# A change to a kernel

A Trainium2 kernel in Tile for eight cores. Each change is traced through the code before it is run; then its result is given, and at the end why.

## The inputs

From the reference program:

~~~python
kernel_name = 'mk_decoder_postln_d1_seqx_r4_422b66'
~~~

The reference program's inputs, by name, type and shape, before any split over the cores:

~~~text
x: bfloat16 [16, 128, 1024]
ctx_4096: bfloat16 [16, 128, 1024]
L0_attn_W_in: bfloat16 [4096, 1024]
L0_attn_conv_w: bfloat16 [2048, 4]
L0_attn_conv_b: bfloat16 [2048]
L0_attn_W_x: bfloat16 [96, 2048]
L0_attn_W_dt: bfloat16 [2048, 64]
L0_attn_b_dt: bfloat16 [2048]
L0_attn_A_log: bfloat16 [2048, 16]
L0_attn_D: bfloat16 [2048]
L0_attn_W_out: bfloat16 [1024, 2048]
L0_xattn_Wq: bfloat16 [512, 128]
L0_xattn_Wk: bfloat16 [512, 128]
L0_xattn_Wv: bfloat16 [512, 128]
L0_xattn_Wo: bfloat16 [128, 512]
L0_xattn_bo: bfloat16 [128]
L0_xattn_g: bfloat16 [1, 128, 1]
L0_ffn_router_w: bfloat16 [4, 1024]
L0_ffn_A: bfloat16 [4, 16, 1024]
L0_ffn_B: bfloat16 [4, 1024, 16]
~~~

## The kernel

This version passes the check below.

~~~python
import contextlib
import math
import concourse.bass as bass
import concourse.tile as tile
from concourse import mybir
from concourse.masks import make_identity
from concourse.kernels.custom_comms.operand import get_peer_info
from concourse.libnrt import ArmIdentity
BF = mybir.dt.bfloat16
F32 = mybir.dt.float32
ACT = mybir.ActivationFunctionType
ALU = mybir.AluOpType
AX = mybir.AxisListType
P = 128
H = 1024
DIN = 2048
KT = 16
N = 16
R = 64
NB = 2
HB = 8
def input_shard_spec():
    r = ("core_a", "core_b", "hbm")
    return {"x": (r, None, None), "ctx_4096": (r, None, None)}
def kernel(tc, ins, outs):
    nc = tc.nc
    pe, dve, act, pool, sp = nc.tensor, nc.vector, nc.scalar, nc.gpsimd, nc.sync
    with (
        tc.sbuf_pool(name="const", bufs=1) as cp,
        tc.psum_pool(name="psum", bufs=1) as pp,
    ):
        def st(shape, dt, name, tag=None, bufs=1):
            return cp.tile(shape, dt, name=name, tag=tag or name, bufs=bufs)
        def ps(tag, name, dt=F32, bufs=2):
            w = 512 if dt == F32 else 1024
            return pp.tile([P, w], dt, name=name, tag=tag, bufs=bufs)
        TAGS = {"pb": 2, "y": 1, "f": 1, "wo": 4}
        rot = {"any": [["pb", "wo", "f", "wo", "pb", "wo", "y", "wo"], 0],
               "pro": [["wo", "pb", "wo", "f", "wo", "pb", "wo"], 0],
               "fill": [["wo", "f", "wo", "wo", "wo"], 0],
               "f": [["f"], 0]}
        def rps(which, name, dt=F32):
            lst, k = rot[which]
            rot[which][1] += 1
            t = lst[k % len(lst)]
            return ps(t, name, dt, TAGS[t])
        E = mybir.EngineType
        ms = contextlib.ExitStack()
        ms.enter_context(tc.manual_schedule(engines={E.PE, E.DVE, E.Activation, E.Pool}))
        xT = st([P, HB, 256], BF, "xT")
        WkT = st([P, 1, 512], BF, "WkT")
        WqT = st([P, 1, 512], BF, "WqT")
        WoT = st([P, 4, P], BF, "WoT")
        ctxTt = st([P, NB, HB, P], BF, "ctxTt")
        ctxT = [ctxTt[:, b] for b in range(NB)]
        wxT = st([P, KT, 96], BF, "wxT")
        ctx = st([P, NB, H], BF, "ctx")
        wv = st([P, 4, P], BF, "wv")
        smallw = st([16, 6 * P], BF, "smallw")
        alog = st([16, P, N], BF, "alog", "dB")
        wdt = st([P, KT, R], BF, "wdt")
        wdtT = st([R + 1, DIN], BF, "wdtT")
        bo = st([P, 1], BF, "bo")
        gg = st([P, 1], BF, "gg")
        wbx = [st([P, HB, 1024], BF, f"wbx{i}", "win", 4) for i in range(2)]
        wbg = [st([P, HB, 1024], BF, f"wbg{i}", "win", 4) for i in range(2)]
        win = [wbx[i // 2][:, :, (i % 2) * 512:(i % 2) * 512 + 512] for i in range(4)]
        wing = [wbg[i // 2][:, :, (i % 2) * 512:(i % 2) * 512 + 512] for i in range(4)]
        x_in = ins["x"]
        W_in = ins["L0_attn_W_in"]
        tr = sp.dma_start_transpose
        act.dma_start(out=ctx[:], in_=ins["ctx_4096"][:, :, :].rearrange("b c n -> c b n"))
        act.dma_start(out=smallw[:, 0:512], in_=ins["L0_attn_conv_w"][:, :].rearrange("(k p) j -> k (p j)", p=P))
        act.dma_start(out=smallw[:, 512:640], in_=ins["L0_attn_conv_b"][:].rearrange("(k p) -> k p", p=P))
        act.dma_start(out=smallw[:, 640:768], in_=ins["L0_attn_D"][:].rearrange("(k p) -> k p", p=P))
        act.dma_start(out=alog[:], in_=ins["L0_attn_A_log"][:, :].rearrange("(k p) n -> k p n", p=P))
        act.dma_start(out=wdtT[R:R + 1, :], in_=ins["L0_attn_b_dt"][:].rearrange("(o d) -> o d", o=1))
        tr(out=WkT[:], in_=ins["L0_xattn_Wk"][:, :])
        tr(out=xT[:], in_=x_in[:, :, :].rearrange("b t h -> (b t) h"))
        for i in range(2):
            tr(out=wbx[0][:, :, i * 256:(i + 1) * 256], in_=W_in[i * 256:(i + 1) * 256, :])
        for i in range(1, 4):
            tr(out=win[i], in_=W_in[i * 512:(i + 1) * 512, :])
            if i == 1:
                tr(out=wxT[:], in_=ins["L0_attn_W_x"][:, :])
        sp.dma_start(out=wdt[:], in_=ins["L0_attn_W_dt"][:, :].rearrange("(k p) r -> p k r", p=P))
        for i in range(4):
            tr(out=wing[i], in_=W_in[DIN + i * 512:DIN + (i + 1) * 512, :])
            if i == 0:
                tr(out=WoT[:], in_=ins["L0_xattn_Wo"][:, :])
                for b in range(NB):
                    tr(out=ctxT[b], in_=ins["ctx_4096"][b, :, :])
                sp.dma_start(out=wv[:], in_=ins["L0_xattn_Wv"][:, :].rearrange("(k p) c -> p k c", p=P))
                sp.dma_start(out=bo[:], in_=ins["L0_xattn_bo"][:].rearrange("(o u) -> o u", u=1))
                sp.dma_start(out=gg[:], in_=ins["L0_xattn_g"][:, :, :].rearrange("a c u -> c (a u)"))
        tr(out=WqT[:], in_=ins["L0_xattn_Wq"][:, :])
        ident = st([P, P], BF, "ident")
        make_identity(nc, ident[:])
        ones = st([P, P], BF, "ones")
        dve.memset(ones[:], 1.0)
        c_mh = st([P, 8], F32, "c_mh")
        dve.memset(c_mh[:], -0.5)
        c_eps = st([P, 1], F32, "c_eps")
        dve.memset(c_eps[:], 1e-5)
        xpads = [st([P, 2, NB, P + 3], BF, f"xpad{i}") for i in range(3)]
        for i in range(3):
            dve.memset(xpads[i][:, :, :, 0:3], 0.0)
        onehot = st([32, 32, P], BF, "onehot", "kh")
        dve.memset(onehot[:], 0.0)
        pool.affine_select(out=onehot[:], in_=onehot[:], compare_op=ALU.not_equal, fill=1.0, base=0, pattern=[[-1, 32], [0, P]], channel_multiplier=1)
        hsel = st([P, 4, 8], BF, "hsel")
        dve.memset(hsel[:], 0.0)
        for k in range(4):
            for j in range(2):
                dve.memset(hsel[64 * j:64 * j + 64, k, 2 * k + j:2 * k + j + 1], 1.0)
        hselT = st([8, 512], BF, "hselT")
        nhselT = st([8, 512], BF, "nhselT")
        trilt = st([P, 4, 4], F32, "trilt")
        dve.memset(trilt[:], 0.0)
        for e in range(1, 4):
            dve.memset(trilt[:, e, 0:e], 1.0)
        NA = 2
        a_buf = [st([P, NB, N, P], BF, f"abuf{i}") for i in range(NA)]
        for i in range(NA):
            dve.memset(a_buf[i][:, :, :, 0:1], 0.0)
        tsT = st([R + 1, NB, P], BF, "tsT")
        dve.memset(tsT[R:R + 1, :, :], 1.0)
        mx2 = st([P, NB, 4, 2], F32, "mx2")
        kq = [(b, k, hf) for b in range(NB) for k in range(4) for hf in range(2)]
        def kmax():
            if kq:
                b, k, hf = kq.pop(0)
                pk = rps("pro", "kps")
                pe.matmul(pk[:], WkT[:, 0, k * P:(k + 1) * P], ctx[:, b, hf * 512:(hf + 1) * 512], start=True, stop=True)
                dve.tensor_reduce(mx2[:, b, k, hf:hf + 1], pk[:], AX.X, ALU.max)
        for _ in range(3):
            kmax()
        cvec = st([P, 6, KT], F32, "cvec")
        pt = rps("pro", "cvps", BF)
        for j in range(4):
            pe.transpose(pt[:, j * KT:(j + 1) * KT], smallw[:, 0:512].rearrange("k (p j) -> k j p", j=4)[:, j, :], ident[0:16, 0:16])
        for j in range(2):
            pe.transpose(pt[:, (4 + j) * KT:(5 + j) * KT], smallw[:, 512 + j * P:512 + (j + 1) * P], ident[0:16, 0:16])
        dve.tensor_copy(cvec[:].rearrange("p a b -> p (a b)"), pt[:, 0:6 * KT])
        for _ in range(4):
            kmax()
        nA = st([P, KT, N], F32, "nA")
        def neg_a():
            pt = rps("pro", "alps", BF)
            for n in range(N):
                pe.transpose(pt[:, n * KT:(n + 1) * KT], alog[:, :, n], ident[0:16, 0:16])
            act.activation(nA[:].rearrange("p k n -> p n k"), pt[:, 0:N * KT].rearrange("p (n k) -> p n k", n=N), ACT.Exp)
            act.preload_act_table_set("silu_and_others")
        u = st([P, KT, NB, P], BF, "u")
        cvd_t = st([P, 2, 2, 4, P], BF, "cvd_t", "gh")
        acc_t = st([P, 2, 2, NB, P], F32, "acc_t", "Cb")
        pssm = ps("y", "pssm", F32, 1)
        Dd = st([P, KT, P], BF, "Dd")
        convd = {}
        for s_ in range(1, 8, 2):
            convd[s_] = cvd_t[:, (s_ // 2) % 2]
        def build_convd(s_):
            for j in range(2):
                for jj in range(4):
                    pool.tensor_scalar(convd[s_][:, j, jj, :], ident[:], cvec[:, jj, 2 * s_ + j:2 * s_ + j + 1], None, ALU.mult)
        build_convd(1)
        build_convd(3)
        def ssm_mm(kt):
            for b in range(NB):
                pe.matmul(pssm[:, b * 96:(b + 1) * 96], u[:, kt, b, :], wxT[:, kt, :], start=(kt == 0 and b == 0), stop=(kt == KT - 1), skip_group_check=True)
        def in_proj(s_):
            pi = rps("pro", "inps")
            for j in range(2):
                kt = 2 * s_ + j
                for hb in range(HB):
                    pe.matmul(pi[:, j * 256:(j + 1) * 256], win[kt // 4][:, hb, (kt % 4) * P:(kt % 4 + 1) * P], xT[:, hb, :], start=(hb == 0), stop=(hb == HB - 1))
            act.activation(xpads[s_ % 3][:, :, :, 3:], pi[:].rearrange("p (k b t) -> p k b t", k=2, b=NB), ACT.Copy)
        def conv(s_):
            xpad = xpads[s_ % 3]
            if s_ % 2:
                pc = rps("pro", "cvps2")
                for j in range(2):
                    for jj in range(4):
                        pe.matmul(pc[:, j * 256:(j + 1) * 256], convd[s_][:, j, jj, :], xpad[:, j, :, jj:jj + P], start=(jj == 0), stop=(jj == 3))
                srcs = [pc[:, j * 256:(j + 1) * 256].rearrange("p (b t) -> p b t", b=NB) for j in range(2)]
                if s_ + 4 < 8:
                    build_convd(s_ + 4)
            else:
                acc = acc_t[:, (s_ // 2) % 2]
                for j in range(2):
                    kt = 2 * s_ + j
                    dve.tensor_scalar(acc[:, j], xpad[:, j, :, 0:P], cvec[:, 0, kt:kt + 1], None, ALU.mult)
                    for jj in range(1, 4):
                        dve.scalar_tensor_tensor(acc[:, j], xpad[:, j, :, jj:jj + P], cvec[:, jj, kt:kt + 1], acc[:, j], ALU.mult, ALU.add)
                srcs = [acc[:, j] for j in range(2)]
            for j in range(2):
                kt = 2 * s_ + j
                act.activation(u[:, kt, :, :], srcs[j], ACT.Silu, bias=cvec[:, 4, kt:kt + 1])
        def wdt_tr(g4):
            pt = rps("pro", "wdtps", BF)
            for j in range(8):
                pe.transpose(pt[0:R, j * P:(j + 1) * P], wdt[:, g4 * 8 + j, :], ident[:])
            dve.tensor_copy(wdtT[0:R, g4 * 1024:(g4 + 1) * 1024], pt[0:R, :])
        for s_ in range(8):
            in_proj(s_)
            if s_ == 0:
                neg_a()
            if s_ >= 1:
                conv(s_ - 1)
            kmax()
            if s_ == 2:
                kmax()
            if s_ >= 3:
                ssm_mm(2 * s_ - 6)
                ssm_mm(2 * s_ - 5)
        ssm_mm(10)
        ssm_mm(11)
        conv(7)
        act.preload_act_table_set("softplus")
        wdt_tr(0)
        ssm_mm(12)
        ssm_mm(13)
        wdt_tr(1)
        ssm_mm(14)
        ssm_mm(15)
        pool.tensor_scalar(nA[:], nA[:], -1.0, None, ALU.mult)
        for kt in range(KT):
            pool.tensor_scalar(Dd[:, kt, :], ident[:], cvec[:, 5, kt:kt + 1], None, ALU.mult)
        ssm = st([P, NB, 96], F32, "ssm")
        dve.tensor_copy(ssm[:].rearrange("p b c -> p (b c)"), pssm[:, 0:192])
        sq = st([P, NB, 96], F32, "sq")
        dve.tensor_tensor(sq[:], ssm[:], ssm[:], ALU.mult)
        ssq = st([P, 3, NB], F32, "ssq")
        rms = st([P, 3, NB], F32, "rms")
        dve.tensor_reduce(ssq[:, 0, :], sq[:, :, 0:R], AX.X, ALU.add)
        dve.tensor_scalar(ssq[:, 0, :], ssq[:, 0, :], 1.0 / R, 1e-6, ALU.mult, ALU.add)
        pool.tensor_tensor(rms[:, 0, :], ssq[:, 0, :], c_mh[:, 0:2], ALU.pow)
        dve.tensor_reduce(ssq[:, 1:3, :].rearrange("p a b -> p b a"), sq[:, :, R:96].rearrange("p b (a n) -> p b a n", a=2), AX.X, ALU.add)
        dve.tensor_scalar(ssq[:, 1:3, :], ssq[:, 1:3, :], 1.0 / N, 1e-6, ALU.mult, ALU.add)
        pool.tensor_tensor(rms[:, 1:3, :].rearrange("p a b -> p (a b)"), ssq[:, 1:3, :].rearrange("p a b -> p (a b)"), c_mh[:, 0:4], ALU.pow)
        tsn = st([P, NB, R], BF, "tsn")
        Bf = st([P, NB, N], BF, "Bf")
        Cf = st([P, NB, N], BF, "Cf")
        for b in range(NB):
            dve.tensor_scalar(tsn[:, b, :], ssm[:, b, 0:R], rms[:, 0, b:b + 1], None, ALU.mult)
        pt = rps("pro", "tsps", BF)
        for b in range(NB):
            pe.transpose(pt[0:R, b * P:(b + 1) * P], tsn[:, b, :], ident[:])
        dve.tensor_copy(tsT[0:R, :, :].rearrange("p b t -> p (b t)"), pt[0:R, 0:256])
        for b in range(NB):
            dve.tensor_scalar(Cf[:, b, :], ssm[:, b, R + N:96], rms[:, 2, b:b + 1], None, ALU.mult)
        for b in range(NB):
            dve.tensor_scalar(Bf[:, b, :], ssm[:, b, R:R + N], rms[:, 1, b:b + 1], None, ALU.mult)
        dt = st([P, KT, NB, P], BF, "dt")
        dtuT = {}
        dtu = [st([P, 2, NB, P], BF, f"dtu{k2}", "dtu", 8) for k2 in range(KT // 2)]
        Cb = st([P, NB, N, P], BF, "Cb")
        dB = st([P, NB, N, P], BF, "dB")
        CT = st([32, P], BF, "CT")
        def dt_part(k2):
            pd = rps("pro", "dtps")
            for j in range(2):
                kt = 2 * k2 + j
                pe.matmul(pd[:, j * 256:(j + 1) * 256], wdtT[:, kt * P:(kt + 1) * P], tsT[:].rearrange("p b t -> p (b t)"), start=True, stop=True)
            act.activation(dt[:, 2 * k2:2 * k2 + 2, :, :].rearrange("p k b t -> p (k b t)"), pd[:], ACT.Softplus)
        def dtu_mul(k2, eng):
            eng.tensor_tensor(dtu[k2][:], dt[:, 2 * k2:2 * k2 + 2, :, :], u[:, 2 * k2:2 * k2 + 2, :, :], ALU.mult)
        def dtu_tr(k2, eng, which="fill"):
            pt = rps(which, "dtuTps", BF)
            for b in range(NB):
                for j in range(2):
                    pe.transpose(pt[:, (b * 2 + j) * P:(b * 2 + j + 1) * P], dtu[k2][:, j, b, :], ident[:])
            dtuT[k2] = st([P, NB, 256], BF, f"dtuT{k2}", "dtuT", 3)
            o, i = dtuT[k2][:], pt[:, 0:512].rearrange("p (b d) -> p b d", b=2)
            if eng is act:
                act.activation(o, i, ACT.Copy)
            else:
                eng.tensor_copy(o, i)
        def build_dB(b, q):
            qs = slice(4 * q, 4 * q + 4)
            dve.tensor_tensor(dB[:, b, qs, :], ident[:].unsqueeze(1).to_broadcast([P, 4, P]), Bf[:, b, qs].unsqueeze(2).to_broadcast([P, 4, P]), ALU.mult)
        def build_Cb(b, q, eng):
            pc = rps("fill", "cbps")
            for n in range(4):
                pe.matmul(pc[:, n * P:(n + 1) * P], onehot[:, b * N + 4 * q + n, :], CT[:], start=True, stop=True)
            o = Cb[:, b, 4 * q:4 * q + 4, :].rearrange("p n t -> p (n t)")
            if eng is act:
                act.activation(o, pc[:], ACT.Copy)
            else:
                eng.tensor_copy(o, pc[:])
        def do_a(kt, n):
            act.activation(a_buf[kt % NA][:, :, n, 1:P], dt[:, kt, :, 1:P], ACT.Exp, scale=nA[:, kt, n:n + 1])
        dt_part(0)
        pt = rps("pro", "CTps", BF)
        pe.transpose(pt[0:32, 0:P], Cf[:].rearrange("p b n -> p (b n)"), ident[:])
        dve.tensor_copy(CT[:], pt[0:32, 0:P])
        dtu_mul(0, dve)
        build_dB(0, 0)
        for k2 in range(1, 8):
            dt_part(k2)
            if k2 == 3:
                dtu_tr(0, dve, "pro")
                build_dB(0, 1)
                build_dB(1, 0)
            if k2 < 7:
                dtu_mul(k2, pool)
        act.preload_act_table_set("exp_and_others")
        for n in range(4):
            do_a(0, n)
        build_Cb(0, 0, dve)
        build_dB(1, 1)
        for n in range(4, 8):
            do_a(0, n)
        build_Cb(0, 1, dve)
        early = {
            0: [lambda: build_Cb(1, 0, act), lambda: build_Cb(1, 1, act)],
            1: [lambda: build_dB(0, 2), lambda: build_Cb(0, 2, act)],
            2: [lambda: build_dB(0, 3), lambda: build_Cb(0, 3, dve)],
            3: [lambda: build_dB(1, 2), lambda: build_Cb(1, 2, act)],
            4: [lambda: build_dB(1, 3), lambda: build_Cb(1, 3, act)],
            5: [lambda: dtu_mul(7, dve)],
        }
        gth = {}
        gh = st([P, KT, NB, P], BF, "gh")
        MT = [st([P, 4, P], BF, f"MT{b}") for b in range(NB)]
        W2 = st([P, 8, P], BF, "W2")
        rAT = st([P, HB, 68], BF, "rAT")
        BTt = st([P, H], BF, "BT", "wxT")
        BT = BTt[0:R, :]
        gsc = st([P, 1], F32, "gsc")
        bog = st([P, 1], F32, "bog")
        bof = st([P, 1], F32, "bof")
        rA = st([P, H], BF, "rA", "wdt")
        Bn = st([P, HB, 4, 16], BF, "Bn")
        sp.dma_start(out=rA[0:64, :], in_=ins["L0_ffn_A"][:, :, :].rearrange("e r d -> (e r) d"))
        sp.dma_start(out=rA[64:68, :], in_=ins["L0_ffn_router_w"][:, :])
        for e in range(4):
            sp.dma_start(out=Bn[:, :, e, :], in_=ins["L0_ffn_B"][e, :, :].rearrange("(k p) r -> p k r", p=P))
        woutT = [st([P, KT, 512], BF, f"woutT{i}", "win", 4) for i in range(2)]
        for i in range(2):
            tr(out=woutT[i][:], in_=ins["L0_attn_W_out"][i * 512:(i + 1) * 512, :])
        def gate(k2):
            box = []
            def part(z):
                j, hh = z // 2, z % 2
                if z == 0:
                    box.append(rps("fill", "gtps"))
                pi = box[0]
                kt = 2 * k2 + j
                for hb in range(hh * 4, hh * 4 + 4):
                    pe.matmul(pi[:, j * 256:(j + 1) * 256], wing[kt // 4][:, hb, (kt % 4) * P:(kt % 4 + 1) * P], xT[:, hb, :], start=(hb == 0), stop=(hb == HB - 1))
                if z == 3:
                    act.activation(gh[:, 2 * k2:2 * k2 + 2, :, :].rearrange("p k b t -> p (k b t)"), pi[:], ACT.Copy, scale=0.5)
            return [lambda z=z: part(z) for z in range(4)]
        def gtanh(k2):
            gth[k2] = st([P, 512], BF, f"gth{k2}", "gth", 2)
            act.activation(gth[k2][:], gh[:, 2 * k2:2 * k2 + 2, :, :].rearrange("p k b t -> p (k b t)"), ACT.Tanh)
        def f_w2(o2_):
            pw = rps("fill", "w2ps")
            for k in range(4):
                pe.matmul(pw[:, k * P:(k + 1) * P], wv[o2_ * 64:o2_ * 64 + 64, k, :], WoT[o2_ * 64:o2_ * 64 + 64, k, :], start=True, stop=True)
            act.activation(W2[:].rearrange("p (k o) c -> p o k c", o=2)[:, o2_], pw[:].rearrange("p (k c) -> p k c", k=4), ACT.Copy)
        def f_misc():
            dve.tensor_scalar(gsc[:], gg[:], math.sqrt(128.0), None, ALU.mult)
            dve.tensor_tensor(bog[:], bo[:], gsc[:], ALU.mult)
            dve.tensor_copy(bof[:], bo[:])
            pt = rps("fill", "hselps", BF)
            for k in range(4):
                pe.transpose(pt[0:8, k * P:(k + 1) * P], hsel[:, k, :], ident[:])
            act.activation(hselT[:], pt[0:8, 0:512], ACT.Copy)
            act.activation(nhselT[:], pt[0:8, 0:512], ACT.Copy, scale=-1.0)
        def f_rA():
            pt = rps("f", "rAps", BF)
            for hb in range(HB):
                pe.transpose(pt[:, hb * 68:(hb + 1) * 68], rA[0:68, hb * P:(hb + 1) * P], ident[0:68, 0:68])
            act.activation(rAT[:].rearrange("p a b -> p (a b)"), pt[:, 0:HB * 68], ACT.Copy)
        def f_BT():
            pt = rps("f", "BTps", BF)
            for hb in range(HB):
                pe.transpose(pt[0:R, hb * P:(hb + 1) * P], Bn[:, hb, :, :].rearrange("p e r -> p (e r)"), ident[:])
            act.activation(BT, pt[0:R, :], ACT.Copy, scale=4.0)
        def ctx_items(b, wh):
            mxb = st([P, 4], BF, f"mxb{b}")
            nmx = st([1, 512], BF, f"nmx{b}", "nmx", 1)
            kh = st([P, HB, 512], BF, f"kh{b}", "kh")
            G = st([P, 512], BF, f"G{b}", "smallw", 1)
            rks = st([P, 4], F32, f"rks{b}")
            def f0():
                dve.tensor_tensor(mxb[:], mx2[:, b, :, 0], mx2[:, b, :, 1], ALU.max)
                pt = rps(wh, "mxps", BF)
                for k in range(4):
                    pe.transpose(pt[0:1, k * P:(k + 1) * P], mxb[:, k:k + 1], ident[:])
                act.activation(nmx[:], pt[0:1, 0:512], ACT.Copy, scale=-1.0)
            def f1(t8):
                pk = rps(wh, "khps")
                pe.matmul(pk[:], ctx[:, b, t8 * P:(t8 + 1) * P], WkT[:, 0, :], start=True, stop=False)
                pe.matmul(pk[:], ones[0:1, :], nmx[:], start=False, stop=True)
                act.activation(kh[:, t8, :], pk[:], ACT.Exp)
            box = []
            def f2(hh):
                if hh == 0:
                    box.append(rps(wh, "gps"))
                for t8 in range(hh * 4, hh * 4 + 4):
                    pe.matmul(box[0][:], ctxT[b][:, t8, :], kh[:, t8, :], start=(t8 == 0), stop=(t8 == 7))
                if hh == 1:
                    act.activation(G[:], box[0][:], ACT.Copy)
            def f3():
                pks = rps(wh, "ksps")
                for k in range(4):
                    for t8 in range(8):
                        pe.matmul(pks[:, k:k + 1], kh[:, t8, k * P:(k + 1) * P], ones[:, 0:1], start=(t8 == 0), stop=(t8 == 7))
                dve.reciprocal(rks[:], pks[:, 0:4])
                dve.tensor_scalar(rks[:], rks[:], 64 ** -0.5, None, ALU.mult)
            def f4():
                pm = rps(wh, "mps")
                for h in range(8):
                    k, o = h // 2, (h % 2) * 64
                    pe.matmul(pm[o:o + 64, k * P:(k + 1) * P], G[:, h * 64:(h + 1) * 64], W2[:, h, :], start=True, stop=True)
                for k in range(4):
                    act.activation(MT[b][:, k, :], pm[:, k * P:(k + 1) * P], ACT.Copy, scale=rks[:, k:k + 1])
            return [f0] + [(lambda t8=t8: f1(t8)) for t8 in range(8)] + [lambda: f2(0), lambda: f2(1), f3, f4]
        WO0 = 66
        ev = []
        for k2 in range(1, 8):
            ev.append((16 * k2 - 9, lambda k2=k2: dtu_tr(k2, act, "fill" if k2 < 5 else "f")))
        for k2 in range(8):
            for z, f in enumerate(gate(k2)):
                ev.append((5 + 7 * k2 + 1.75 * z, f))
            ev.append((16 * k2 + 11.5, lambda k2=k2: gtanh(k2)))
        for i_, f in enumerate([lambda: f_w2(0), lambda: f_w2(1), f_misc] + ctx_items(0, "fill")):
            ev.append((11 + 3 * i_, f))
        for i_, f in enumerate(ctx_items(1, "f") + [f_rA, f_BT]):
            ev.append((WO0 + 4 + 3.4 * i_ - (1.7 if i_ == 10 else 0), f))
        ev.sort(key=lambda z: z[0])
        yg = gh
        NU = KT * 8
        LAG = 5
        def unit(i):
            kt, w = i // 8, i % 8
            p, z = w // 2, w % 2
            hf, b = (p // 2, p % 2) if kt < KT - 1 else (p % 2, p // 2)
            return kt, hf, b, 2 * hf + z
        pbt, hct, wo = {}, {}, []
        ybank = ps("y", "ybank", F32, 1)
        xtok = st([P, NB, H], BF, "xtok", "wdtT")
        def do_b(i):
            kt, hf, b, q = unit(i)
            pbt[i] = ps("pb", "pbps", F32, 2)
            pe.matmul(pbt[i][:], dtuT[kt // 2][:, b, (kt % 2) * P:(kt % 2 + 1) * P], dB[:, b, 4 * q:4 * q + 4, :], start=True, stop=True)
        hbox = []
        def do_scan(i):
            kt, hf, b, q = unit(i)
            if i % 2 == 0:
                hbox.append(st([P, 1024], BF, "h", "h", 3))
            h = hbox[-1]
            z = i % 2
            dve.tensor_tensor_scan(h[:, z * 512:(z + 1) * 512], a_buf[kt % NA][:, b, 4 * q:4 * q + 4, :].rearrange("p n t -> p (n t)"), pbt.pop(i)[:], 0.0, ALU.mult, ALU.add)
            if z == 1:
                hc = st([P, 1024], BF, "hc", "hc", 4)
                if i >= NU - 4:
                    for zz in range(2):
                        dve.tensor_tensor(hc[:, zz * 512:(zz + 1) * 512], h[:, zz * 512:(zz + 1) * 512], Cb[:, b, 8 * hf + 4 * zz:8 * hf + 4 * zz + 4, :].rearrange("p n t -> p (n t)"), ALU.mult)
                else:
                    pool.tensor_tensor(hc[:], h[:], Cb[:, b, 8 * hf:8 * hf + 8, :].rearrange("p n t -> p (n t)"), ALU.mult)
                hct[i - 1] = hc[:, 0:512]
                hct[i] = hc[:, 512:1024]
        def ycols(kt, b):
            return (kt % 2) * 256 + b * P
        def do_nsum(i):
            kt, hf, b, q = unit(i)
            if i % 8 == 0:
                c = ycols(kt, 0)
                pe.matmul(ybank[:, c:c + 256], Dd[:, kt, :], u[:, kt, :, :], start=True, stop=False, skip_group_check=True)
            hc = hct.pop(i)
            c = ycols(kt, b)
            for n in range(4):
                pe.matmul(ybank[:, c:c + P], ident[:], hc[:, n * P:(n + 1) * P], start=False, stop=(q == 3 and n == 3), skip_group_check=True)
        def do_gate(kt, b0, nb, eng):
            t2 = st([P, 256], BF, "t2", "t2", 2)
            c = ycols(kt, b0)
            g0 = (kt % 2) * 256 + b0 * P
            dve.scalar_tensor_tensor(t2[:, 0:nb * P], gth[kt // 2][:, g0:g0 + nb * P], 1.0, ybank[:, c:c + nb * P], ALU.add, ALU.mult)
            eng.tensor_tensor(yg[:, kt, b0:b0 + nb, :].rearrange("p b t -> p (b t)"), t2[:, 0:nb * P], gh[:, kt, b0:b0 + nb, :].rearrange("p b t -> p (b t)"), ALU.mult)
        def wo_start():
            for b in range(NB):
                for hf in range(2):
                    t = ps("wo", f"wops{b}{hf}", F32, 4)
                    pe.matmul(t[:], ident[:], xtok[:, b, hf * 512:(hf + 1) * 512], start=True, stop=False)
                    wo.append(t)
        def wo_mm(kt, z):
            b, hf = z // 2, z % 2
            pe.matmul(wo[z][:], yg[:, kt, b, :], woutT[hf][:, kt, :], start=False, stop=(kt == KT - 1))
        wk = 0
        do_b(0)
        for i in range(NU):
            kt, w = i // 8, i % 8
            if i + 1 < NU:
                do_b(i + 1)
            do_scan(i)
            for f in early.pop(i, []):
                f()
            if kt == 0 and w < 2:
                for n in range(8 + 4 * w, 12 + 4 * w):
                    do_a(0, n)
            if kt + 1 < KT:
                do_a(kt + 1, 2 * w)
                do_a(kt + 1, 2 * w + 1)
            if 0 <= i - LAG < NU - 6:
                do_nsum(i - LAG)
            while ev and i >= ev[0][0]:
                ev.pop(0)[1]()
            if i == WO0 - 2:
                sp.dma_start(out=xtok[:], in_=x_in[:, :, :].rearrange("b t h -> t b h"))
            if w == LAG and kt >= 1:
                do_gate(kt - 1, 0, NB, pool)
            if i == WO0:
                wo_start()
            elif i > WO0:
                for _ in range(2 if i > NU - 8 else 1):
                    if wk // 4 <= (i - LAG - 2) // 8 - 1 and wk < 4 * (KT - 1):
                        wo_mm(wk // 4, wk % 4)
                        wk += 1
            if i == NU - 2:
                do_nsum(NU - 6)
                do_nsum(NU - 5)
        while ev:
            ev.pop(0)[1]()
        act.preload_act_table_set("natural_log_exp_and_others")
        L_ = KT - 1
        do_gate(L_, 0, 1, dve)
        while wk < 4 * (KT - 1):
            wo_mm(wk // 4, wk % 4)
            wk += 1
        wo_mm(L_, 0)
        wo_mm(L_, 1)
        for i in range(NU - 4, NU):
            do_nsum(i)
        def last_gate():
            do_gate(L_, 1, 1, dve)
            wo_mm(L_, 2)
            wo_mm(L_, 3)
        HF = [slice(0, 512), slice(512, 1024)]
        x12 = st([P, 4, H], BF, "x12", "dB")
        x1 = [x12[:, b, :] for b in range(NB)]
        x2 = [x12[:, 2 + b, :] for b in range(NB)]
        eT = [st([P, 4, H], BF, "eT0", "Cb"), st([P, 4, H], BF, "eT1", "u")]
        t8k = st([P, 4, H], BF, "t8k", "dt")
        o2t = st([P, 4, 2, 512], BF, "o2t", "kh")
        rnt = st([P, 4, 512], F32, "rnt", "abuf0")
        rrt = st([P, NB, H], F32, "rrt", "abuf1")
        def ln_stats(st6, src, hf):
            dve.bn_stats(st6[:, hf, :], src)
        def ln_scale(st6, b, tag):
            mv = st([P, 2], F32, f"mv{tag}{b}")
            dve.bn_aggr(mv[:], st6[:].rearrange("p a b -> p (a b)"))
            lv = st([P, 3], F32, f"lv{tag}{b}")
            act.activation(lv[:, 0:1], mv[:, 1:2], ACT.Ln, bias=c_eps[:, 0:1])
            act.activation(lv[:, 1:2], lv[:, 0:1], ACT.Exp, scale=-0.5)
            dve.tensor_scalar(lv[:, 2:3], mv[:, 0:1], lv[:, 1:2], -1.0, ALU.mult, ALU.mult)
            return mv, lv
        def ln_apply(lv, out_ap, src, eng, mv):
            if eng is act:
                act.activation(out_ap, src, ACT.Identity, bias=lv[:, 2:3], scale=lv[:, 1:2])
            else:
                dve.tensor_scalar(out_ap, src, mv[:, 0:1], lv[:, 1:2], ALU.subtract, ALU.mult)
        r2 = set()
        st6b = [st([P, 2, 6], F32, f"st6b{b}") for b in range(NB)]
        def ln1(b):
            st6 = st([P, 2, 6], F32, f"st6a{b}")
            for hf in range(2):
                ln_stats(st6, wo[b * 2 + hf][:], hf)
            mv, lv = ln_scale(st6, b, "a")
            yield
            for hf in range(2):
                ln_apply(lv, x1[b][:, HF[hf]], wo[b * 2 + hf][:], act if hf == 0 else dve, mv)
            yield
        def item(b, t8):
            pq = rps("any", "qps")
            nmax = st([P, 8], BF, f"nmax{b}{t8}", "nmax", 4)
            pe.matmul(pq[:], x1[b][:, t8 * P:(t8 + 1) * P], WqT[:, 0, :], start=True, stop=True, skip_group_check=True)
            dve.tensor_reduce(nmax[:], pq[:].rearrange("p (h d) -> p h d", h=8), AX.X, ALU.max)
            yield
            pt = rps("any", "mxT", BF)
            m = st([8, P], BF, f"m{b}{t8}", "m8", 4)
            pe.transpose(pt[0:8, 0:P], nmax[:], ident[:])
            act.activation(m[:], pt[0:8, 0:P], ACT.Copy)
            yield
            ee = st([P, 2, 512], BF, f"ee{b}{t8}", "h", 3)
            pe.matmul(pq[:], m[:], nhselT[:], start=False, stop=True, skip_group_check=True)
            act.activation(ee[:, 0, :], pq[:], ACT.Exp)
            yield
            rs = st([P, 2, 8], F32, f"rs{b}{t8}", "rs", 4)
            e3 = ee[:, 0, :].rearrange("p (h d) -> p h d", h=8)
            dve.tensor_reduce(rs[:, 0, :], e3, AX.X, ALU.add)
            dve.reciprocal(rs[:, 1, :], rs[:, 0, :])
            pool.tensor_tensor(ee[:, 1, :].rearrange("p (h d) -> p h d", h=8), e3, rs[:, 1, :].unsqueeze(2).to_broadcast([P, 8, 64]), ALU.mult)
            yield
            yield
            pt = rps("any", "eTps", BF)
            for k in range(4):
                pe.transpose(pt[:, k * P:(k + 1) * P], ee[:, 1, k * P:(k + 1) * P], ident[:])
            o, i_ = eT[b][:, :, t8 * P:(t8 + 1) * P], pt[:, 0:512].rearrange("p (k n) -> p k n", k=4)
            if t8 % 2 == 0:
                act.activation(o, i_, ACT.Copy)
            else:
                dve.tensor_copy(o, i_)
            yield
        def half(b, hf):
            sl = HF[hf]
            o2, sq2 = o2t[:, b * 2 + hf, 0, :], o2t[:, b * 2 + hf, 1, :]
            rn = rnt[:, b * 2 + hf, :]
            po = rps("any", "o2ps")
            for k in range(4):
                pe.matmul(po[:], MT[b][:, k, :], eT[b][:, k, sl], start=(k == 0), stop=(k == 3))
            act.activation(sq2, po[:], ACT.Square, bias=bof[:])
            act.activation(o2, po[:], ACT.Identity, bias=bog[:], scale=gsc[:])
            yield
            pn = rps("any", "nps")
            pe.matmul(pn[:], ones[:], sq2, start=True, stop=True)
            act.activation(rn, pn[:], ACT.Ln)
            act.activation(rn, rn, ACT.Exp, scale=-0.5)
            yield
            dve.scalar_tensor_tensor(o2, rn, 1e12, o2, ALU.min, ALU.mult)
            pool.tensor_tensor(rrt[:, b, sl], o2, x1[b][:, sl], ALU.add)
            yield
            ln_stats(st6b[b], rrt[:, b, sl], hf)
            r2.add((b, hf))
            yield
        def post(b):
            mv, lv = ln_scale(st6b[b], b, "b")
            yield
            for hf in range(2):
                ln_apply(lv, x2[b][:, HF[hf]], rrt[:, b, HF[hf]], act if hf == 0 else dve, mv)
            pt = rps("any", "x2T", BF)
            for hb in range(HB):
                pe.transpose(pt[:, hb * P:(hb + 1) * P], x2[b][:, hb * P:(hb + 1) * P], ident[:])
            x2T = t8k[:, b, :].rearrange("p (a c) -> p a c", a=HB)
            act.activation(t8k[:, b, 0:512], pt[:, 0:512], ACT.Copy)
            dve.tensor_copy(t8k[:, b, 512:1024], pt[:, 512:1024])
            yield
            pl = rps("any", "lmps")
            for hb in range(HB):
                pe.matmul(pl[:, 0:68], x2T[:, hb, :], rAT[:, hb, :], start=(hb == 0), stop=(hb == HB - 1))
            lm = st([P, 68], F32, f"lm{b}")
            dve.tensor_copy(lm[:], pl[:, 0:68])
            lg = lm[:, 64:68]
            nm = st([P, 4], F32, f"nm{b}")
            dve.tensor_reduce(nm[:, 0:1], lg, AX.X, ALU.max, negate=True)
            ex = st([P, 4], F32, f"ex{b}")
            act.activation(ex[:], lg, ACT.Exp, bias=nm[:, 0:1])
            l_j = lg.unsqueeze(1).to_broadcast([P, 4, 4])
            l_e = lg.unsqueeze(2).to_broadcast([P, 4, 4])
            gt = st([P, 4, 4], F32, f"gt{b}")
            eq = st([P, 4, 4], F32, f"eq{b}")
            dve.tensor_tensor(eq[:], l_j, l_e, ALU.is_equal)
            dve.tensor_tensor(gt[:], l_j, l_e, ALU.is_gt)
            dve.tensor_tensor(eq[:], eq[:], trilt[:], ALU.mult)
            dve.tensor_tensor(gt[:], gt[:], eq[:], ALU.add)
            rk = st([P, 4], F32, f"rk{b}")
            dve.tensor_reduce(rk[:], gt[:], AX.X, ALU.add)
            gv = st([P, 4], F32, f"gv{b}")
            dve.scalar_tensor_tensor(gv[:], rk[:], 1.5, ex[:], ALU.is_lt, ALU.mult)
            yield
            dve.tensor_reduce(nm[:, 1:2], gv[:], AX.X, ALU.add)
            dve.reciprocal(nm[:, 2:3], nm[:, 1:2])
            gm = st([P, 4, 16], BF, f"gm{b}")
            dve.scalar_tensor_tensor(gm[:], lm[:, 0:64].rearrange("p (e r) -> p e r", e=4), nm[:, 2:3], gv[:].unsqueeze(2).to_broadcast([P, 4, 16]), ALU.mult, ALU.mult)
            yield
            pt = rps("any", "gmT", BF)
            pe.transpose(pt[0:R, 0:P], gm[:].rearrange("p e r -> p (e r)"), ident[:])
            gmT = st([R, P], BF, f"gmT{b}")
            dve.tensor_copy(gmT[:], pt[0:R, 0:P])
            yield
            st6 = st([P, 2, 6], F32, f"st6c{b}")
            r3 = []
            for hf in range(2):
                pd = rps("any", "dlps")
                pe.matmul(pd[:], ident[:], x2[b][:, HF[hf]], start=True, stop=False)
                pe.matmul(pd[:], gmT[:], BT[:, HF[hf]], start=False, stop=True)
                ln_stats(st6, pd[:], hf)
                r3.append(pd)
            yield
            mv, lv = ln_scale(st6, b, "c")
            mine = t8k[:, 2 + b, :]
            for hf in range(2):
                ln_apply(lv, mine[:, HF[hf]], r3[hf][:], act if hf == 0 else dve, mv)
            yield
        def run(gens):
            return [g for g in gens if next(g, 1) is None]
        ms.close()
        l0, l1 = ln1(0), ln1(1)
        run([l0])
        last_gate()
        run([l0])
        live = []
        tick = 0
        queue = [(b, t8) for b in range(NB) for t8 in range(8)]
        nfin = {}
        posted = set()
        while queue or live or len(posted) < NB:
            live = run(live)
            if queue:
                b, t8 = queue.pop(0)
                g = item(b, t8)
                next(g)
                def fin(g=g, b=b, hf=t8 // 4):
                    yield from g
                    nfin[b, hf] = nfin.get((b, hf), 0) + 1
                live.append(fin())
            if tick < 2:
                run([l1])
            for b in range(NB):
                for hf in range(2):
                    if nfin.get((b, hf)) == 4:
                        nfin[b, hf] = 0
                        live.insert(0, half(b, hf))
                if b not in posted and (b, 0) in r2 and (b, 1) in r2:
                    posted.add(b)
                    live.insert(0, post(b))
            tick += 1
        arms = [ArmIdentity(k, n=128) for k in range(128)]
        at = {a.logical: a.pa for a in arms}
        mine = [t8k[:, 2 + b, :] for b in range(NB)]
        every = [st([P, 8, H], BF, f"every{b}", "win", 4) for b in range(NB)]
        o = outs[0][:, :, :].rearrange("(r b) t f -> b t r f", b=NB)
        with tc.collective(replica_groups=[list(range(8))], shared_outs=[e[:] for e in every], sems=NB) as cc:
            for b in range(NB):
                for arm in tc.SwitchCoreId([E.Pool, E.SP], n=128):
                    base, r = arm.logical - arm.logical % 8, arm.logical % 8
                    if r:
                        to = get_peer_info(arm.pa, at[base])
                        cc.remote_dma(every[b][:, r, :], mine[b], remote_sem=cc.sems[b], pid=to.peer_pid, routing_id=to.peer_routing_id, dma_engine_mask=to.peer_dma_mask)
                    else:
                        if b == 0:
                            cc.wait_entry_barrier(synchronizes=[e[:] for e in every])
                        inc = sum(bin(get_peer_info(at[base + k], at[base]).peer_dma_mask).count("1") for k in range(1, 8))
                        sp.dma_start(out=o[b][:, 0, :], in_=mine[b])
                        cc.wait_inc(cc.sems[b], inc, acquire=[every[b][:]])
                        sp.dma_start(out=o[b][:, 1:8, :], in_=every[b][:, 1:8, :])
~~~

## The check

Each version is built for the chip and then run in the instruction-level simulator with its race detector on. The run must end, and the outputs must be finite and agree with the reference within bounds. A version can fail by a data race, a semaphore race, a deadlock, NaN or inf, wrong values, a read of memory that it has not written, or a refusal by the build. The simulator fills memory that was never written with NaN and refuses most reads of bytes that still belong to an earlier tile. Tile gives a tile its slot at its first write; tiles of one tag take their slots in the order in which the code first writes them, while other ready work may be reordered; a deadlock over slots is found when the kernel is built. The race detector takes semaphore waits and drains, with what follows from them, as order. Queue order serves between TensorE's matmuls and transposes, except in the row-tile case below; on another engine it does not order a compute instruction's write after an earlier compute instruction's read, whatever the distance. It also counts as data races, when nothing orders them, two engines on one PSUM bank and 32-partition quadrant, reads included; two matmuls from different row tiles of one tiling mode into one bank and quadrant; and two Pool instructions in which different Q7 cores both read or both write the same 16 partitions, the cores being counted from each operand's start partition. A wait on an engine's compute instruction covers its earlier compute instructions. Most reads of SBUF or PSUM bytes last written under another tensor's name are refused, padding included.

## Change 1, to the kernel above

~~~diff
--- before.py
+++ after.py
@@ -39,6 +39,7 @@
                "pro": [["wo", "pb", "wo", "f", "wo", "pb", "wo"], 0],
                "fill": [["wo", "f", "wo", "wo", "wo"], 0],
                "f": [["f"], 0]}
+        later = []
         def rps(which, name, dt=F32):
             lst, k = rot[which]
             rot[which][1] += 1
@@ -114,7 +115,11 @@
             for j in range(2):
                 dve.memset(hsel[64 * j:64 * j + 64, k, 2 * k + j:2 * k + j + 1], 1.0)
         hselT = st([8, 512], BF, "hselT")
-        nhselT = st([8, 512], BF, "nhselT")
+        nhselT = st([P, 512], BF, "nhselT")
+        pool.memset(nhselT[:], 0.0)
+        m_buf = [st([P, P], BF, f"mbuf{i}") for i in range(4)]
+        for i in range(4):
+            pool.memset(m_buf[i][:], 0.0)
         trilt = st([P, 4, 4], F32, "trilt")
         dve.memset(trilt[:], 0.0)
         for e in range(1, 4):
@@ -368,7 +373,7 @@
             for k in range(4):
                 pe.transpose(pt[0:8, k * P:(k + 1) * P], hsel[:, k, :], ident[:])
             act.activation(hselT[:], pt[0:8, 0:512], ACT.Copy)
-            act.activation(nhselT[:], pt[0:8, 0:512], ACT.Copy, scale=-1.0)
+            act.activation(nhselT[0:8, :], pt[0:8, 0:512], ACT.Copy, scale=-1.0)
         def f_rA():
             pt = rps("f", "rAps", BF)
             for hb in range(HB):
@@ -409,8 +414,10 @@
                 for k in range(4):
                     for t8 in range(8):
                         pe.matmul(pks[:, k:k + 1], kh[:, t8, k * P:(k + 1) * P], ones[:, 0:1], start=(t8 == 0), stop=(t8 == 7))
-                dve.reciprocal(rks[:], pks[:, 0:4])
-                dve.tensor_scalar(rks[:], rks[:], 64 ** -0.5, None, ALU.mult)
+                def fin():
+                    dve.reciprocal(rks[:], pks[:, 0:4])
+                    dve.tensor_scalar(rks[:], rks[:], 64 ** -0.5, None, ALU.mult)
+                later.append(fin)
             def f4():
                 pm = rps(wh, "mps")
                 for h in range(8):
@@ -421,16 +428,17 @@
             return [f0] + [(lambda t8=t8: f1(t8)) for t8 in range(8)] + [lambda: f2(0), lambda: f2(1), f3, f4]
         WO0 = 66
         ev = []
+        tanh_at = {}
         for k2 in range(1, 8):
             ev.append((16 * k2 - 9, lambda k2=k2: dtu_tr(k2, act, "fill" if k2 < 5 else "f")))
         for k2 in range(8):
             for z, f in enumerate(gate(k2)):
                 ev.append((5 + 7 * k2 + 1.75 * z, f))
-            ev.append((16 * k2 + 11.5, lambda k2=k2: gtanh(k2)))
+            tanh_at[16 * k2 + 11] = k2
         for i_, f in enumerate([lambda: f_w2(0), lambda: f_w2(1), f_misc] + ctx_items(0, "fill")):
             ev.append((11 + 3 * i_, f))
         for i_, f in enumerate(ctx_items(1, "f") + [f_rA, f_BT]):
-            ev.append((WO0 + 4 + 3.4 * i_ - (1.7 if i_ == 10 else 0), f))
+            ev.append((WO0 + 4 + 3 * i_, f))
         ev.sort(key=lambda z: z[0])
         yg = gh
         NU = KT * 8
@@ -490,7 +498,7 @@
         def wo_mm(kt, z):
             b, hf = z // 2, z % 2
             pe.matmul(wo[z][:], yg[:, kt, b, :], woutT[hf][:, kt, :], start=False, stop=(kt == KT - 1))
-        wk = 0
+        wk = last_ev = 0
         do_b(0)
         for i in range(NU):
             kt, w = i // 8, i % 8
@@ -507,8 +515,13 @@
                 do_a(kt + 1, 2 * w + 1)
             if 0 <= i - LAG < NU - 6:
                 do_nsum(i - LAG)
-            while ev and i >= ev[0][0]:
+            if i in tanh_at:
+                gtanh(tanh_at[i])
+            while later and i >= last_ev + 2:
+                later.pop(0)()
+            if ev and i >= ev[0][0] and (i < WO0 or i >= last_ev + 2):
                 ev.pop(0)[1]()
+                last_ev = i
             if i == WO0 - 2:
                 sp.dma_start(out=xtok[:], in_=x_in[:, :, :].rearrange("b t h -> t b h"))
             if w == LAG and kt >= 1:
@@ -523,11 +536,10 @@
             if i == NU - 2:
                 do_nsum(NU - 6)
                 do_nsum(NU - 5)
-        while ev:
-            ev.pop(0)[1]()
+                do_gate(KT - 1, 0, 1, dve)
+        assert not ev and not later, (len(ev), len(later))
         act.preload_act_table_set("natural_log_exp_and_others")
         L_ = KT - 1
-        do_gate(L_, 0, 1, dve)
         while wk < 4 * (KT - 1):
             wo_mm(wk // 4, wk % 4)
             wk += 1
@@ -581,9 +593,9 @@
             dve.tensor_reduce(nmax[:], pq[:].rearrange("p (h d) -> p h d", h=8), AX.X, ALU.max)
             yield
             pt = rps("any", "mxT", BF)
-            m = st([8, P], BF, f"m{b}{t8}", "m8", 4)
+            m = m_buf[t8 % 4]
             pe.transpose(pt[0:8, 0:P], nmax[:], ident[:])
-            act.activation(m[:], pt[0:8, 0:P], ACT.Copy)
+            act.activation(m[0:8, :], pt[0:8, 0:P], ACT.Copy)
             yield
             ee = st([P, 2, 512], BF, f"ee{b}{t8}", "h", 3)
             pe.matmul(pq[:], m[:], nhselT[:], start=False, stop=True, skip_group_check=True)
~~~

### Trace

1. The hunks, in order.
 - `later = []`: a Python list of deferred closures.
 - `nhselT` grows from 8 to 128 partitions, [P, 512] BF, with a Pool memset. `m_buf` is four [P, P] BF tiles with Pool memsets.
 - `f_misc` writes `nhselT[0:8, :]`.
 - `f3` no longer writes `rks` inline. The closure `fin` goes into `later`; it touches `pks` (PSUM) and `rks`.
 - `gtanh` leaves `ev` for the dict `tanh_at`, keyed `16 * k2 + 11`. It touches `gh` and `gth`.
 - The second context's events are spaced 3 apart, not 3.4, without the 1.7 shift.
 - The unit loop runs `gtanh`, then `later`, then at most one event. From `WO0` on, events are at least two trips apart.
 - `do_gate(KT - 1, 0, 1, dve)` moves into trip `NU - 2`. The draining loop becomes an assert.
 - `m` becomes `m_buf[t8 % 4]`, with rows 0:8 written by ACT.

2. `nhselT` and `m_buf`. The matmul `pe.matmul(pq[:], m[:], nhselT[:], ...)` now contracts over 128 partitions. Rows 8 to 127 of both operands come from `pool.memset(..., 0.0)`, and rows 0:8 from ACT later, under the same tile names. The added products are 0 times 0. Both operands start at partition 0, and Pool writes SBUF only, which is legal. Space: `nhselT` still costs 1024 bytes per partition, and tag "m8" (4 x 256 bytes) gives way to four tiles of 256 bytes. The sum does not grow.

3. Reuse of `m_buf[t8 % 4]`: does item 4 overwrite item 0's `m` before its matmul? The write after the read is on one tile, so Tile tracks it. Item 0's matmul is also traced one step after its `m` write, before item 4 begins. This closes.

4. The event times, sorted. Gate parts fall at 5, 6.75, 8.5, 10.25 for k2=0, then 12, 13.75, and so on. `dtu_tr` falls at 7, 23, 39, 55, ... The first context list falls at 11, 14, ..., 56. One event per trip gives:
 - trip 5: gate 0 part 0
 - trip 6: none (6.75 > 6)
 - trip 7: part 1
 - trip 8: `dtu_tr(1)`
 - trip 9: part 2
 - trip 10: none (10.25 > 10)
 - trip 11: part 3

5. `gtanh(0)` is at `tanh_at[11]`. Is `gh[:, 0:2]` written by then? Its writer is the `if z == 3:` branch of part 3: `act.activation(gh[:, 2 * k2:2 * k2 + 2, ...], pi[:], ACT.Copy, scale=0.5)`. In trip 11 the code runs `if i in tanh_at: gtanh(tanh_at[i])` first, and only afterwards `ev.pop(0)[1]()`. So the Tanh that reads `gh[:, 0:2]` is traced before the Copy that writes it. In the version before, 11.5 sorted after 10.25, so the tanh ran at trip 12, after the Copy at trip 11.

6. What does that read find? No other line writes `gh` earlier: `do_gate` writes `yg = gh` first at trip 13 (kt=1, w=5). The tile `gh` has tag "gh", shared with `cvd_t`, which held the convolution diagonals. At trip 11 `gh` has had no first write, so it has no bytes of its own; the place still carries `cvd_t`'s data or unwritten bytes. ACT is under `manual_schedule`, so the traced order is its order, and a dependency on a later write cannot be inferred. This is a read of memory never written under that name. The finding stands.

7. Later tanh trips: `gtanh(1)` at 27 needs gate 1 part 3 (time 17.25), which runs at trip 18. `gtanh(2)` at 43 needs part 3 at 24.25, run at trip 26. The others have more margin. Only k2=0 is hit.

8. `f3` and `f4` of context 0. Carried forward one event per trip, with the backlog:
 - trip 47: gate 6 part 0
 - trip 48: `f2(0)`
 - trip 49: part 1
 - trip 50: `f2(1)`
 - trip 51: part 2
 - trip 52: none
 - trip 53: part 3 (52.25)
 - trip 54: `f3` (53)
 - trip 55: gate 7 part 0 (54)
 - trip 56: `dtu_tr(4)` (55)
 - trip 57: gate 7 part 1 (55.75)
 - trip 58: `f4` (56)
 - trip 59: gate 7 part 2
 - trip 60: part 3

9. When does `fin` run? The guard is `i >= last_ev + 2`, and every trip from 53 to 60 sets `last_ev = i`. At trip 58 the test is 58 >= 59, which is false. The first true test is trip 62 (62 >= 62). `f4` at trip 58 therefore reads `scale=rks[:, k:k + 1]` before `dve.reciprocal(rks[:], ...)` has written it. `rks0` has no writer outside `fin`. This is a second read of a tile never written.

10. Does holding `pks` until trip 62 also deadlock slots? Counting "fill" calls: 8 for `build_Cb`, then 23 events up to `f2`, so `f3` is number 31, and 31 % 5 = 1 selects "f". Numbers 32, 33 and 34 (gate 7, `dtu_tr(4)`, `f4`) all take "wo". The next "f" user is `f0` of context 1 at trip 70, after `fin`. No cycle.

11. Context 1: `dtu_tr(7)` and `f3` tie at 103. The events run `dtu_tr(7)` at trip 103 and `f3` at 105. At trip 107 the guard 107 >= 107 runs `fin` ahead of `f4` in that same trip. In order. The last event, time 112, ends well before 127, so the assert holds: 18 events at two-trip spacing from 70 need 36 trips out of 58.

12. `do_gate(15, 0, 1, dve)` at trip 126: for kt = 15, `unit` gives b = 0 for w = 0 to 3, that is units 120 to 123. `do_nsum(NU - 6)` and `do_nsum(NU - 5)` are 122 and 123, traced just before. Units 120 and 121 went at trips 125 and 126. `gth[7]` was written at trip 123. Complete.

13. Forecast: the first fault met is trip 11, where `gtanh(0)` reads `gh[:, 0:2]` ahead of its first write by gate 0 part 3. The `rks0` read at trip 58 is a second fault of the same kind. Both are fixed by the Python trace order, hence certain on every schedule. NaN downstream would be a consequence of the same reads, and a refusal by the build is a less likely shape. The expected outcome is a read of memory never written or still another tile's.

Verdict before the run: it reads memory that it has not written, or goes out of bounds (chance of passing: 2 in 100).

### Result

The version read memory that it had not written, or went out of bounds.

~~~text
concourse.bass_interp.WorkerFailure: Worker process crashed during simulation: 1 (exit code 1), 2 (exit code 1), 3 (exit code 1), 4 (exit code 1), 5 (exit code 1), 6 (exit code 1), 7 (exit code 1), 8 (exit code 1)
Worker 1 raised RuntimeError: Attempt to read data for sbuf tensor gh_724 (id: 70) accessed memory that's potentially conflicting with
- cvd_t_233 (line 33, id: 47)
(The other workers' errors are in this exception's `raised`, and on stderr.)
~~~

## Trying a fix

Steps 5 and 6 found it: the refused tensor gh_724 is the `gh` that `gtanh(0)` reads at trip 11, and cvd_t_233 is the tag's earlier tile, `cvd_t`. Step 9's read of `rks0` at trip 58, ahead of `fin`, is the same slip and is mended too.

~~~diff
--- before.py
+++ after.py
@@ -420,4 +420,6 @@
                 later.append(fin)
             def f4():
+                while later:
+                    later.pop(0)()
                 pm = rps(wh, "mps")
                 for h in range(8):
@@ -435,5 +437,5 @@
             for z, f in enumerate(gate(k2)):
                 ev.append((5 + 7 * k2 + 1.75 * z, f))
-            tanh_at[16 * k2 + 11] = k2
+            tanh_at[16 * k2 + 12] = k2
         for i_, f in enumerate([lambda: f_w2(0), lambda: f_w2(1), f_misc] + ctx_items(0, "fill")):
             ev.append((11 + 3 * i_, f))
~~~

`gtanh(0)` moves to trip 12, after the Copy of trip 11 and before `do_gate(0, ...)` at trip 13; `gtanh(7)` at 124 still precedes trip 126. `f4` now empties `later` first, so `rks0` is written at trip 58, while context 1 still runs `fin` at 107. No tile is added, and the tag "f" slot is free sooner than before. The unseen tail, with the wider matmul operands, is the remaining risk. Chance of passing: 87 in 100.

The patched version passed the check.

The patched version was not run on a chip. It cures the fault: both reads now follow their writes. The second hunk also moves the other seven Tanhs one trip later, which they did not need. One-event trips and a deferred `fin` remain; in context 0 `fin` now runs just before `f4`'s own work. By the printed order, calling `gtanh` after the event pop would also have mended trip 11 (not run). Neither hunk was tested alone.

## Why change 1 failed

The rule comes from the check: most reads of SBUF or PSUM bytes last written under another tensor's name are refused. Before the change the Tanh was an event at 11.5, sorted after the Copy at 10.25, and `f3` wrote `rks` inline ahead of `f4`.

A chip would likewise be harmed, by the code: ACT would take Tanh of leftover convolution diagonals, and `do_gate(0, ...)` would multiply by 1 plus that `gth[0]` (not run).

The trace in hindsight. The forecast was right, and for the cause reported. Steps 4 to 6 decided it and hold. The recount agrees: `f3` in trip 54, `f4` in trip 58, first true `later` guard in trip 62, 31 earlier "fill" calls before `f3`, units 120 to 123 summed by trip 126. The message settles the form that step 13 left open, a refused read and not NaN or a build refusal. It does not settle steps 8 and 9, since the run stopped at the first refused read. The patched version mends both places in one run, so these steps still rest on the printed arithmetic. Its pass bears out steps 2, 3 and 12 and the assert of step 11, which found no fault. It does not test step 10, since `fin` of context 0 now runs at trip 58 and not 62; but the failing version had already got past the build, where a deadlock over slots is found, and that bears step 10 out.

To carry over. When a list of timed events is split into a fixed table and a queue that runs one per trip, recompute the trip of each producer and check its place within the trip against its consumer, above all where the tile reuses a tag.
